# A change to a kernel

A Trainium2 kernel in Tile for eight cores. Each change is traced through the code before it is run; then its result is given, and at the end why.

## The inputs

From the reference program:

~~~python
kernel_name = 'mk_conv_preact_d4_conv_nchw512_r2_dc5b54'
~~~

The reference program's inputs, by name, type and shape, before any split over the cores:

~~~text
x: bfloat16 [32, 256, 28, 28]
L0_conv_gate_w: bfloat16 [8, 256]
L0_conv_gate_b: bfloat16 [8]
L0_conv_expert_w: bfloat16 [8, 256, 256]
L1_conv_dw_w: bfloat16 [256, 1, 3, 3]
L1_conv_dw_b: bfloat16 [256]
L1_conv_bn1_g: bfloat16 [256]
L1_conv_bn1_b: bfloat16 [256]
L1_conv_bn1_m: bfloat16 [256]
L1_conv_bn1_v: bfloat16 [256]
L1_conv_pw_w: bfloat16 [256, 256, 1, 1]
L1_conv_pw_b: bfloat16 [256]
L1_conv_bn2_g: bfloat16 [256]
L1_conv_bn2_b: bfloat16 [256]
L1_conv_bn2_m: bfloat16 [256]
L1_conv_bn2_v: bfloat16 [256]
L2_conv_Wqkv: bfloat16 [256, 768]
L2_conv_bqkv: bfloat16 [768]
L2_conv_Wln: bfloat16 [256, 256]
L2_conv_bln: bfloat16 [256]
~~~

## The kernel

This version passes the check below.

~~~python
import numpy as np
import ml_dtypes
import concourse.tile as tile
from concourse import mybir
BF = mybir.dt.bfloat16
F32 = mybir.dt.float32
AF = mybir.ActivationFunctionType
OP = mybir.AluOpType
AX = mybir.AxisListType
NBIG = 16
NI = 4
HW = 784
P = 128
def input_shard_spec():
    return {"x": (("core_a", "core_b", "hbm"), None, None, None)}
def kernel(tc, ins, outs):
    nc = tc.nc
    V, S, G, T = nc.vector, nc.scalar, nc.gpsimd, nc.tensor
    out = outs[0]
    x = ins["x"]
    ident_np = np.eye(P, dtype=np.float32).astype(ml_dtypes.bfloat16)
    grp = np.zeros((P, P), np.float32)
    for i in range(0, P, 8):
        grp[i:i + 8, i:i + 8] = 1.0 / (8 * HW)
    ident_d = nc.inline_tensor(ident_np, name="c_ident")
    grp_d = nc.inline_tensor(grp, name="c_grp")
    with tc.sbuf_pool(name="cst", bufs=1) as cst, \
         tc.sbuf_pool(name="wk", bufs=2) as wk, \
         tc.sbuf_pool(name="sml", bufs=4) as sml, tc.sbuf_pool(name="rcvp", bufs=1) as rcvp, \
         tc.psum_pool(name="ps", bufs=3) as pp, \
         tc.psum_pool(name="pss", bufs=2) as pps:
        ppt = pps
        xs = []
        for i in range(NI):
            xt = cst.tile([P, 2, HW], BF, name=f"x{i}")
            xs.append(xt)
        def load_x(i, eng):
            eng.dma_start(out=xs[i][:], in_=x[i].rearrange("(k p) h w -> p k (h w)", p=P))
        load_x(0, nc.sync)
        grp_t = cst.tile([P, P], F32, name="grp_t")
        nc.scalar.dma_start(out=grp_t[:], in_=grp_d[:])
        ident = cst.tile([P, P], BF, name="ident")
        nc.scalar.dma_start(out=ident[:], in_=ident_d[:])
        gw = cst.tile([8, 256], BF, name="gw")
        nc.scalar.dma_start(out=gw[:], in_=ins["L0_conv_gate_w"][:, :])
        gbr = cst.tile([1, 8], BF, name="gbr")
        nc.scalar.dma_start(out=gbr[:], in_=ins["L0_conv_gate_b"][:].rearrange("(o k) -> o k", o=1))
        ew = cst.tile([P, 8, 2, 256], BF, name="ew")
        ewr = ins["L0_conv_expert_w"][:, :, :].rearrange("k (c p) i -> p k c i", p=P)
        for c in range(2):
            nc.sync.dma_start(out=ew[:, 4 * c:4 * c + 4], in_=ewr[:, 4 * c:4 * c + 4])
        load_x(1, nc.sync)
        dww = cst.tile([P, 2, 9], BF, name="dww")
        nc.gpsimd.dma_start(out=dww[:], in_=ins["L1_conv_dw_w"][:, :, :, :].rearrange("(k p) a b c -> p k (a b c)", p=P))
        pvn = ["L1_conv_dw_b", "L1_conv_bn1_g", "L1_conv_bn1_b", "L1_conv_bn1_m", "L1_conv_bn1_v",
               "L1_conv_pw_b", "L1_conv_bn2_g", "L1_conv_bn2_b", "L1_conv_bn2_m", "L1_conv_bn2_v", "L2_conv_bln"]
        pvb = cst.tile([P, len(pvn) + 3, 2], BF, name="pvb")
        for j, n in enumerate(pvn):
            nc.gpsimd.dma_start(out=pvb[:, j, :], in_=ins[n][:].rearrange("(k p) -> p k", p=P))
        nj = len(pvn)
        nc.gpsimd.dma_start(out=pvb[:, nj:nj + 3, :], in_=ins["L2_conv_bqkv"][:].rearrange("(j k p) -> p j k", p=P, k=2))
        pww = cst.tile([P, 2, 256], BF, name="pww")
        nc.sync.dma_start(out=pww[:], in_=ins["L1_conv_pw_w"][:, :, :, :].rearrange("(c p) i a b -> p c (i a b)", p=P))
        wqkv = cst.tile([P, 2, 768], BF, name="wqkv")
        nc.sync.dma_start(out=wqkv[:], in_=ins["L2_conv_Wqkv"][:, :].rearrange("(c p) o -> p c o", p=P))
        wln = cst.tile([P, 2, 256], BF, name="wln")
        nc.sync.dma_start(out=wln[:], in_=ins["L2_conv_Wln"][:, :].rearrange("(c p) o -> p c o", p=P))
        bkr = cst.tile([1, 256], BF, name="bkr")
        nc.sync.dma_start(out=bkr[:], in_=ins["L2_conv_bqkv"][256:512].rearrange("(o k) -> o k", o=1))
        load_x(2, nc.sync)
        load_x(3, nc.sync)
        ones_f = cst.tile([P, P], F32, name="ones_f")
        V.memset(ones_f[:], 1.0)
        ones_b = cst.tile([P, P], BF, name="ones_b")
        V.memset(ones_b[:], 1.0)
        eps_t = cst.tile([P, 1], F32, name="eps_t")
        V.memset(eps_t[:], 1e-5)
        zer = cst.tile([P, 64], BF, name="zer")
        V.memset(zer[:], 0.0)
        ks_t = cst.tile([P, 8], F32, name="ks_t")
        for j in range(8):
            V.memset(ks_t[:, j:j + 1], float(j + 1))
        def ps2(rows=P):
            t = pp.tile([P, 2, 512], F32, name="mm", tag="mm")
            return t
        def psm(shape):
            t = pps.tile([P, 512], F32, name="sm", tag="sm")
            return t[:shape[0], :shape[1]]
        def st(shape, name, dt=F32):
            return sml.tile(shape, dt, name=name)
        def gn(stats):
            ps = psm([P, 4])
            T.matmul(ps, lhsT=grp_t[:], rhs=stats[:], start=True, stop=True)
            mv = st([P, 4], "mv")
            V.tensor_copy(mv[:], ps)
            var = st([P, 2], "var")
            V.tensor_tensor(var[:], mv[:, 0:2], mv[:, 0:2], OP.mult)
            V.tensor_tensor(var[:], mv[:, 2:4], var[:], OP.subtract)
            sd = st([P, 2], "sd")
            S.activation(sd[:], var[:], AF.Sqrt, bias=eps_t[:])
            a = st([P, 2], "a")
            V.reciprocal(a[:], sd[:])
            b = st([P, 2], "b")
            V.scalar_tensor_tensor(b[:], mv[:, 0:2], -1.0, a[:], OP.mult, OP.mult)
            return a, b, mv
        def interior(t, k):
            return t[:, k, 1:29, 2:30]
        def int4(t, k):
            return t[:, k, 1:29, 2:30].rearrange("p (u r) c -> p u r c", u=2)
        def pshalf4(ps):
            return ps[:, :, 0:392].rearrange("p u (r c) -> p u r c", c=28)
        def split2(t):
            v = t[:, 0:514]
            import copy
            ap = v[:, 0:256].rearrange("p (c n) -> p c n", c=2)
            return strided(ap, 386)
        def strided(ap, step):
            l = [list(d) for d in ap.ap]
            l[1][0] = step
            return type(ap)(tensor=ap.tensor, offset=ap.offset, ap=l)
        def border(t, m):
            for k in range(2):
                G.tensor_scalar(t[:, k, 0:30:29, 1:31], zer[:, 0:60].rearrange("p (a b) -> p a b", a=2), m[:, k:k + 1], None, OP.add)
                G.tensor_scalar(t[:, k, 1:29, 1:31:29], zer[:, 0:56].rearrange("p (a b) -> p a b", b=2), m[:, k:k + 1], None, OP.add)
        def junkt():
            return wk.tile([P, HW], BF, name="junk", bufs=2)
        def big(name, shape):
            n = int(np.prod(shape[1:]))
            t = wk.tile([P, 1920], BF, name=name, tag="big", bufs=NBIG)
            v = t[:shape[0], 0:n]
            if len(shape) == 3:
                return v.rearrange("p (a b) -> p a b", a=shape[1])
            return v.rearrange("p (a b c) -> p a b c", a=shape[1], b=shape[2])
        gwT = cst.tile([P, 2, 8], F32, name="gwT")
        gbf = cst.tile([1, 8], F32, name="gbf")
        def setup0():
            for c in range(2):
                pt = pps.tile([P, 512], BF, name="smb", tag="sm")
                T.transpose(pt[:, 0:8], gw[:, c * P:(c + 1) * P], ident[0:8, 0:8])
                V.tensor_copy(gwT[:, c, :], pt[:, 0:8])
            V.tensor_copy(gbf[:], gbr[:])
        def stage0(i, env):
            xt = xs[i]
            stt = st([P, 4], "stats0")
            bst = st([P, 2, 2, 6], "bst")
            bag = st([P, 2, 2], "bag")
            for k in range(2):
                for u in range(2):
                    V.bn_stats(bst[:, k, u, :], xt[:, k, u * 392:(u + 1) * 392])
                V.bn_aggr(bag[:, k, :], bst[:, k, :, :])
            V.tensor_scalar(stt[:, 0:2], bag[:, :, 0], float(HW), None, OP.mult)
            V.tensor_tensor(stt[:, 2:4], bag[:, :, 0], bag[:, :, 0], OP.mult)
            V.tensor_tensor(stt[:, 2:4], stt[:, 2:4], bag[:, :, 1], OP.add)
            V.tensor_scalar(stt[:, 2:4], stt[:, 2:4], float(HW), None, OP.mult)
            a, b, mv = gn(stt)
            pl = st([P, 2], "pl")
            V.tensor_tensor(pl[:], stt[:, 0:2], a[:], OP.mult)
            V.scalar_tensor_tensor(pl[:], pl[:], 1.0 / HW, b[:], OP.mult, OP.add)
            plb = wk.tile([P, 2, P], F32, name="plb")
            for k in range(2):
                V.tensor_scalar(plb[:, k, :], ones_f[:], pl[:, k:k + 1], None, OP.mult)
            pz = psm([P, 8])
            T.matmul(pz, lhsT=plb[:, 0, :], rhs=gwT[:, 0, :], start=True, stop=False)
            T.matmul(pz, lhsT=plb[:, 1, :], rhs=gwT[:, 1, :], start=False, stop=False)
            T.matmul(pz, lhsT=ones_f[0:1, :], rhs=gbf[0:1, :], start=False, stop=True)
            z = st([P, 8], "z")
            V.tensor_copy(z[:], pz)
            zs = st([P, 8], "zs")
            V.max(zs[:], z[:])
            cum = st([P, 8], "cum")
            V.tensor_tensor_scan(cum[:], ones_f[:, 0:8], zs[:], 0.0, OP.mult, OP.add)
            kz = st([P, 8], "kz")
            V.tensor_tensor(kz[:], zs[:], ks_t[:], OP.mult)
            sup = st([P, 8], "sup")
            nk = st([P, 1], "nk")
            V.scalar_tensor_tensor(sup[:], kz[:], 1.0, cum[:], OP.add, OP.is_gt, accum_out=nk[:])
            sz = st([P, 8], "sz")
            ck = st([P, 1], "ck")
            V.tensor_tensor_reduce(sz[:], sup[:], zs[:], 1.0, 0.0, OP.mult, OP.add, accum_out=ck[:])
            rn = st([P, 1], "rn")
            V.reciprocal(rn[:], nk[:])
            tau = st([P, 1], "tau")
            V.tensor_scalar(tau[:], ck[:], -1.0, rn[:], OP.add, OP.mult)
            g = st([P, 8], "g")
            V.tensor_scalar(g[:], z[:], tau[:], 0.0, OP.subtract, OP.max)
            gI = wk.tile([P, 8, P], BF, name="gI")
            for j in range(8):
                V.tensor_scalar(gI[:, j, :], ident[:], g[:, j:j + 1], None, OP.mult)
            pw_ = ps2()
            weT = wk.tile([P, 2, 256], BF, name="weT")
            for ic in range(2):
                for oc in range(2):
                    for j in range(8):
                        T.matmul(pw_[:, ic, oc * P:(oc + 1) * P], lhsT=ew[:, j, oc, ic * P:(ic + 1) * P],
                                 rhs=gI[:, j, :], start=(j == 0), stop=(j == 7))
                S.activation(weT[:, ic, :], pw_[:, ic, 0:256], AF.Identity, scale=a[:, ic:ic + 1])
            yield
            nm = st([P, 2], "nm", BF)
            V.tensor_scalar(nm[:], mv[:, 0:2], -1.0, None, OP.mult)
            pb = psm([P, 2])
            for oc in range(2):
                for ic in range(2):
                    T.matmul(pb[:, oc:oc + 1], lhsT=weT[:, ic, oc * P:(oc + 1) * P], rhs=nm[:, ic:ic + 1],
                             start=(ic == 0), stop=(ic == 1))
            bias = st([P, 2], "bias0")
            V.tensor_copy(bias[:], pb)
            x1p = env["x1p"] = big("x1p", [P, 2, 30, 32])
            st1 = st([P, 4], "stats1")
            for oc in range(2):
                ps = ps2()
                for ic in range(2):
                    for u in range(2):
                        T.matmul(ps[:, u, 0:392], lhsT=weT[:, ic, oc * P:(oc + 1) * P],
                                 rhs=xt[:, ic, u * 392:(u + 1) * 392], start=(ic == 0), stop=(ic == 1))
                V.scalar_tensor_tensor(int4(x1p, oc), pshalf4(ps), bias[:, oc:oc + 1],
                                       xt[:, oc, :].rearrange("p (u r c) -> p u r c", u=2, c=28),
                                       OP.add, OP.add, accum_out=st1[:, oc:oc + 1])
                S.activation(junkt()[:].rearrange("p (r c) -> p r c", c=28), interior(x1p, oc), AF.Square,
                             accum_out=st1[:, 2 + oc:3 + oc])
            env["st1"] = st1
            yield
        dwD = cst.tile([P, 18, P], BF, name="dwD")
        pwT = cst.tile([P, 2, 256], BF, name="pwT")
        pv = cst.tile([P, nj + 3, 2], F32, name="pv")
        cc = cst.tile([P, 8, 2], F32, name="cc")
        DWT = float(np.nextafter(np.float32(4.0), np.float32(0)))
        PWT = float(np.nextafter(np.float32(0.001), np.float32(0)))
        def setup1():
            dwf = cst.tile([P, 2, 9], F32, name="dwf")
            V.tensor_copy(dwf[:], dww[:])
            for k in range(2):
                for t in range(9):
                    V.tensor_scalar(dwD[:, k * 9 + t, :], ident[:], dwf[:, k, t:t + 1], None, OP.mult)
            for ic in range(2):
                pt = pps.tile([P, 512], BF, name="smb", tag="sm")
                for oc in range(2):
                    T.transpose(pt[:, oc * P:(oc + 1) * P], pww[:, oc, ic * P:(ic + 1) * P], ident[:])
                V.tensor_copy(pwT[:, ic, :], pt[:, 0:256])
            V.tensor_copy(pv[:], pvb[:])
            dwb, g1, b1, m1, v1, pwb, g2, b2, m2, v2 = [pv[:, j, :] for j in range(10)]
            sd = cst.tile([P, 2, 2], F32, name="sd12")
            S.activation(sd[:, 0, :], v1, AF.Sqrt, bias=eps_t[:])
            S.activation(sd[:, 1, :], v2, AF.Sqrt, bias=eps_t[:])
            V.reciprocal(sd[:], sd[:])
            V.tensor_tensor(cc[:, 0, :], sd[:, 0, :], g1, OP.mult)
            V.tensor_tensor(cc[:, 3, :], sd[:, 1, :], g2, OP.mult)
            sm_ = cst.tile([P, 2], F32, name="dwsum")
            V.tensor_reduce(sm_[:], dwf[:], AX.X, OP.add)
            V.tensor_tensor(cc[:, 1, :], cc[:, 0, :], sm_[:], OP.mult)
            V.tensor_tensor(cc[:, 2, :], dwb, m1, OP.subtract)
            V.tensor_tensor(cc[:, 2, :], cc[:, 2, :], cc[:, 0, :], OP.mult)
            V.tensor_tensor(cc[:, 2, :], cc[:, 2, :], b1, OP.add)
            V.tensor_tensor(cc[:, 4, :], pwb, m2, OP.subtract)
            V.tensor_tensor(cc[:, 4, :], cc[:, 4, :], cc[:, 3, :], OP.mult)
            V.tensor_tensor(cc[:, 4, :], cc[:, 4, :], b2, OP.add)
            V.tensor_scalar(cc[:, 5, :], cc[:, 4, :], -PWT, None, OP.add)
        def stage1(i, env):
            st1 = env["st1"]
            x1p = env["x1p"]
            a, b, mv = gn(st1)
            border(x1p, mv)
            s1 = st([P, 2], "s1")
            V.tensor_tensor(s1[:], a[:], cc[:, 0, :], OP.mult)
            bb = st([P, 2], "bb")
            V.tensor_tensor(bb[:], b[:], cc[:, 1, :], OP.mult)
            V.tensor_tensor(bb[:], bb[:], cc[:, 2, :], OP.add)
            bt = st([P, 2], "bt")
            V.tensor_scalar(bt[:], bb[:], -DWT, None, OP.add)
            h = big("h", [P, 2, HW])
            ind = st([P, 2], "ind")
            for k in range(2):
                ps = ps2()
                for t in range(9):
                    dy, dx = t // 3, t % 3
                    for u in range(2):
                        T.matmul(ps[:, u, 0:392], lhsT=dwD[:, k * 9 + t, :],
                                 rhs=x1p[:, k, 14 * u + dy:14 * u + dy + 14, 1 + dx:29 + dx],
                                 start=(t == 0), stop=(t == 8))
                S.activation(junkt()[:].rearrange("p (u n) -> p u n", u=2), ps[:, :, 0:392], AF.Relu,
                             bias=bt[:, k:k + 1], scale=s1[:, k:k + 1], accum_out=ind[:, k:k + 1])
                S.activation(h[:, k, :].rearrange("p (u n) -> p u n", u=2), ps[:, :, 0:392], AF.Relu,
                             bias=bb[:, k:k + 1], scale=s1[:, k:k + 1])
            yield
            msk = st([P, 2], "msk")
            V.tensor_scalar(msk[:], ind[:], 0.0, None, OP.is_gt)
            pwm = wk.tile([P, 2, 256], BF, name="pwm")
            for k in range(2):
                V.tensor_scalar(pwm[:, k, :], pwT[:, k, :], msk[:, k:k + 1], None, OP.mult)
            ind2 = st([P, 2], "ind2")
            msk2 = st([P, 2], "msk2")
            r = big("r", [P, 2, HW])
            x2 = big("x2", [P, 2, HW])
            st2 = st([P, 4], "stats2")
            for oc in range(2):
                ps = ps2()
                for k in range(2):
                    for u in range(2):
                        T.matmul(ps[:, u, 0:392], lhsT=pwm[:, k, oc * P:(oc + 1) * P],
                                 rhs=h[:, k, u * 392:(u + 1) * 392], start=(k == 0), stop=(k == 1))
                S.activation(junkt()[:].rearrange("p (u n) -> p u n", u=2), ps[:, :, 0:392], AF.Relu,
                             bias=cc[:, 5, oc:oc + 1], scale=cc[:, 3, oc:oc + 1], accum_out=ind2[:, oc:oc + 1])
                S.activation(r[:, oc, :].rearrange("p (u n) -> p u n", u=2), ps[:, :, 0:392], AF.Relu,
                             bias=cc[:, 4, oc:oc + 1], scale=cc[:, 3, oc:oc + 1])
                V.tensor_scalar(msk2[:, oc:oc + 1], ind2[:, oc:oc + 1], 0.0, None, OP.is_gt)
                V.scalar_tensor_tensor(x2[:, oc, :].rearrange("p (r c) -> p r c", c=28),
                                       r[:, oc, :].rearrange("p (r c) -> p r c", c=28), msk2[:, oc:oc + 1],
                                       interior(x1p, oc), OP.mult, OP.add, accum_out=st2[:, oc:oc + 1])
                S.activation(junkt()[:], x2[:, oc, :], AF.Square, accum_out=st2[:, 2 + oc:3 + oc])
            env["x2"], env["st2"] = x2, st2
            yield
        wq = cst.tile([P, 2, 256], BF, name="wq")
        wkv = cst.tile([P, 2, 512], BF, name="wkv")
        wvT = cst.tile([P, 2, 256], BF, name="wvT")
        bqc = cst.tile([P, 2], F32, name="bqc")
        bkc = cst.tile([1, 256], BF, name="bkc")
        bvl = cst.tile([P, 256], F32, name="bvl")
        bout = cst.tile([P, 2], F32, name="bout")
        def setup2():
            rs = cst.tile([P, 2, 2], F32, name="rs")
            V.tensor_reduce(rs[:], wqkv[:, :, 0:512].rearrange("p c (j o) -> p c j o", j=2), AX.X, OP.add)
            V.tensor_scalar(rs[:], rs[:], 1.0 / 256, None, OP.mult)
            for c in range(2):
                V.tensor_scalar(wq[:, c, :], wqkv[:, c, 0:256], rs[:, c, 0:1], None, OP.subtract)
                V.tensor_scalar(wkv[:, c, 0:128], wqkv[:, c, 384:512], rs[:, c, 1:2], None, OP.subtract)
                V.tensor_scalar(wkv[:, c, 128:256], wqkv[:, c, 256:384], rs[:, c, 1:2], None, OP.subtract)
            for d in range(2):
                pt = pps.tile([P, 512], BF, name="smb", tag="sm")
                for c in range(2):
                    T.transpose(pt[:, c * P:(c + 1) * P], wqkv[:, c, 512 + d * P:512 + (d + 1) * P], ident[:])
                V.tensor_copy(wvT[:, d, :], pt[:, 0:256])
            for c in range(2):
                ps = psm([P, 256])
                for d in range(2):
                    T.matmul(ps, lhsT=wvT[:, d, c * P:(c + 1) * P], rhs=wln[:, d, :], start=(d == 0), stop=(d == 1))
                V.tensor_copy(wkv[:, c, 256:512], ps)
            bvb = cst.tile([P, 2, P], BF, name="bvb")
            for d in range(2):
                V.tensor_scalar(bvb[:, d, :], ones_b[:], pv[:, nj + 2, d:d + 1], None, OP.mult)
            ps = psm([P, 256])
            for d in range(2):
                T.matmul(ps, lhsT=bvb[:, d, :], rhs=wln[:, d, :], start=(d == 0), stop=(d == 1))
            V.tensor_copy(bvl[:], ps)
            ps = psm([P, 2])
            for e in range(2):
                for d in range(2):
                    T.matmul(ps[:, e:e + 1], lhsT=wln[:, d, e * P:(e + 1) * P], rhs=pvb[:, nj + 2, d:d + 1],
                             start=(d == 0), stop=(d == 1))
            V.tensor_tensor(bout[:], ps, pv[:, 10, :], OP.add)
            ps = psm([P, 2])
            T.matmul(ps, lhsT=ones_f[:], rhs=pv[:, nj, :], start=True, stop=True)
            bm = cst.tile([P, 3], F32, name="bm")
            V.tensor_reduce(bm[:, 0:1], ps, AX.X, OP.add)
            V.tensor_scalar(bm[:, 0:1], bm[:, 0:1], -1.0 / 256, None, OP.mult)
            V.tensor_scalar(bqc[:], pv[:, nj, :], bm[:, 0:1], None, OP.add)
            V.tensor_reduce(bm[0:1, 1:2], bkr[:], AX.X, OP.add)
            V.tensor_scalar(bm[0:1, 1:2], bm[0:1, 1:2], -1.0 / 256, None, OP.mult)
            V.tensor_scalar(bkc[0:1, 0:128], bkr[0:1, 128:256], bm[0:1, 1:2], None, OP.add)
            V.tensor_scalar(bkc[0:1, 128:256], bkr[0:1, 0:128], bm[0:1, 1:2], None, OP.add)
        def stage2(i, env):
            x2, st2 = env["x2"], env["st2"]
            a, b, mv = gn(st2)
            xn = big("xn", [P, 2, HW])
            for k in range(2):
                V.tensor_scalar(xn[:, k, :], x2[:, k, :], a[:, k:k + 1], b[:, k:k + 1], OP.mult, OP.add)
            kvr = wk.tile([112, 7, 514], BF, name="kvr")
            G.memset(kvr[:, :, 384:386], 1.0)
            k2 = big("k2", [112, 7, 256])
            k2s = st([112, 8], "k2s")
            for t in range(7):
                ps = ppt.tile([112, 512], F32, name="tk", tag="sm")
                T.matmul(ps[:], lhsT=xn[:, 0, t * 112:(t + 1) * 112], rhs=wkv[:, 0, :], start=True, stop=False)
                T.matmul(ps[:, 0:256], lhsT=ones_b[0:1, 0:112], rhs=bkc[0:1, :], start=False, stop=False,
                         skip_group_check=True)
                T.matmul(ps[:], lhsT=xn[:, 1, t * 112:(t + 1) * 112], rhs=wkv[:, 1, :], start=False, stop=True)
                S.activation(k2[:, t, :], ps[:, 0:256], AF.Square, accum_out=k2s[:, t:t + 1])
                V.tensor_copy(kvr[:, t, 128:384], ps[:, 256:512])
            rk = st([112, 8], "rk")
            V.tensor_scalar(rk[:, 0:7], k2s[:, 0:7], 1e-7, None, OP.add)
            V.reciprocal(rk[:, 0:7], rk[:, 0:7])
            for t in range(7):
                V.tensor_scalar(split2(kvr[:, t, :]), k2[:, t, :].rearrange("p (c n) -> p c n", c=2),
                                rk[:, t:t + 1], None, OP.mult)
            q2 = big("q2", [P, 2, HW])
            q4 = big("q4", [P, 2, HW])
            for c in range(2):
                ps = ps2()
                for ci in range(2):
                    for u in range(2):
                        T.matmul(ps[:, u, 0:392], lhsT=wq[:, ci, c * P:(c + 1) * P],
                                 rhs=xn[:, ci, u * 392:(u + 1) * 392], start=(ci == 0), stop=(ci == 1))
                S.activation(q2[:, c, :].rearrange("p (u n) -> p u n", u=2), ps[:, :, 0:392], AF.Square,
                             bias=bqc[:, c:c + 1])
                V.tensor_tensor(q4[:, c, :], q2[:, c, :], q2[:, c, :], OP.mult)
            pq = psm([112, 8])
            for t in range(7):
                for c in range(2):
                    T.matmul(pq[:, t:t + 1], lhsT=q4[:, c, t * 112:(t + 1) * 112], rhs=ones_b[:, 0:1],
                             start=(c == 0), stop=(c == 1))
            sq = st([112, 8], "sq")
            S.activation(sq[:, 0:7], pq[:, 0:7], AF.Sqrt)
            V.tensor_scalar(sq[:, 0:7], sq[:, 0:7], 1e-19, None, OP.max)
            V.reciprocal(sq[:, 0:7], sq[:, 0:7])
            rqb = wk.tile([112, 7, P], BF, name="rqb")
            for t in range(7):
                V.tensor_scalar(rqb[:, t, :], ones_b[0:112, :], sq[:, t:t + 1], None, OP.mult)
            ps = ps2()
            for t in range(7):
                T.matmul(ps[:, t // 4, (t % 4) * 112:(t % 4 + 1) * 112], lhsT=rqb[:, t, :], rhs=ident[0:112, 0:112],
                         start=True, stop=True)
            rq = wk.tile([P, HW], BF, name="rq")
            S.activation(rq[:, 0:448], ps[:, 0, 0:448], AF.Identity)
            S.activation(rq[:, 448:784], ps[:, 1, 0:336], AF.Identity)
            for c in range(2):
                V.tensor_tensor(q2[:, c, :], q2[:, c, :], rq[:], OP.mult)
            yield
            ps = ps2()
            for t in range(7):
                T.matmul(ps[:, 0, 0:386], lhsT=kvr[:, t, 386:514], rhs=kvr[:, t, 128:514], start=(t == 0), stop=(t == 6))
                T.matmul(ps[:, 1, 0:385], lhsT=kvr[:, t, 0:128], rhs=kvr[:, t, 0:385], start=(t == 0), stop=(t == 6))
            offs = [(258, 0, 256), (0, 128, 384)]
            nsq = st([P, 2], "nsq")
            kvf = wk.tile([P, 2, 256], F32, name="kvf")
            kvw = wk.tile([P, 2, 256], BF, name="kvw")
            csum = st([P, 2], "csum")
            jk2 = wk.tile([P, P], F32, name="jk2")
            for c in range(2):
                d0, v0, s0 = offs[c]
                V.tensor_tensor_reduce(jk2[:], ps[:, c, d0:d0 + P], ident[:], 1.0, 0.0, OP.mult, OP.add,
                                       accum_out=nsq[:, c:c + 1])
                V.tensor_copy(csum[:, c:c + 1], ps[:, c, s0:s0 + 1])
                V.scalar_tensor_tensor(kvf[:, c, :], bvl[:], csum[:, c:c + 1], ps[:, c, v0:v0 + 256], OP.mult, OP.add)
            cn = st([P, 2], "cn")
            S.activation(cn[:], nsq[:], AF.Sqrt)
            V.tensor_scalar(cn[:], cn[:], 1e-12, 28.0, OP.max, OP.mult)
            V.reciprocal(cn[:], cn[:])
            for c in range(2):
                V.tensor_scalar(kvw[:, c, :], kvf[:, c, :], cn[:, c:c + 1], None, OP.mult)
            x3p = env["x3p"] = big("x3p", [P, 2, 30, 32])
            st3 = st([P, 4], "stats3")
            for e in range(2):
                ps = ps2()
                for c in range(2):
                    for u in range(2):
                        T.matmul(ps[:, u, 0:392], lhsT=wkv[:, c, 256 + e * P:256 + (e + 1) * P],
                                 rhs=xn[:, c, u * 392:(u + 1) * 392], start=(c == 0), stop=False)
                for c in range(2):
                    for u in range(2):
                        T.matmul(ps[:, u, 0:392], lhsT=kvw[:, c, e * P:(e + 1) * P],
                                 rhs=q2[:, c, u * 392:(u + 1) * 392], start=False, stop=(c == 1))
                V.scalar_tensor_tensor(int4(x3p, e), pshalf4(ps), bout[:, e:e + 1],
                                       x2[:, e, :].rearrange("p (u r c) -> p u r c", u=2, c=28),
                                       OP.add, OP.add, accum_out=st3[:, e:e + 1])
                S.activation(junkt()[:].rearrange("p (r c) -> p r c", c=28), interior(x3p, e), AF.Square,
                             accum_out=st3[:, 2 + e:3 + e])
            env["st3"] = st3
            yield
        og = cst.tile([P, NI, 2, HW], BF, name="og")
        def stage3(i, env):
            st3 = env["st3"]
            x3p = env["x3p"]
            a, b, mv = gn(st3)
            border(x3p, mv)
            a9 = st([P, 2], "a9")
            V.tensor_scalar(a9[:], a[:], 1.0 / 9, None, OP.mult)
            vs = big("vs", [P, 2, 28, 32])
            for k in range(2):
                E = V if i == NI - 1 else G
                E.tensor_tensor(vs[:, k, :, 1:31], x3p[:, k, 0:28, 1:31], x3p[:, k, 1:29, 1:31], OP.add)
                E.tensor_tensor(vs[:, k, :, 1:31], vs[:, k, :, 1:31], x3p[:, k, 2:30, 1:31], OP.add)
                ps = ps2()
                for dx in range(3):
                    for u in range(2):
                        T.matmul(ps[:, u, 0:392], lhsT=ident[:], rhs=vs[:, k, 14 * u:14 * u + 14, 1 + dx:29 + dx],
                                 start=(dx == 0), stop=(dx == 2))
                tmp = wk.tile([P, HW], BF, name="tmpo")
                S.activation(tmp[:].rearrange("p (u n) -> p u n", u=2), ps[:, :, 0:392], AF.Identity,
                             bias=b[:, k:k + 1], scale=a9[:, k:k + 1])
                V.tensor_tensor(og[:, i, k, :].rearrange("p (r c) -> p r c", c=28),
                                tmp[:].rearrange("p (r c) -> p r c", c=28), interior(x3p, k), OP.add)
        def send(i):
            rcv = rcvp.tile([P, 8, 2 * HW], BF, name="rcv")
            with tc.collective(replica_groups=[list(range(8))], shared_outs=[rcv[:]], sems=1) as ccx:
                (sem,) = ccx.sems
                inc = ccx.remote_dma_broadcast_einops(rcv[:], og[:, i].rearrange("p k n -> p (k n)"), remote_sem=sem, repeat="R p f -> S p R f")
                ccx.wait_inc(sem, inc, acquire=[rcv[:]])
            ov = out[:, :, :, :].rearrange("(r i) (k p) h w -> i r p k (h w)", i=NI, p=P)
            for r in range(8):
                nc.sync.dma_start(out=ov[i, r], in_=rcv[:, r].rearrange("p (k n) -> p k n", k=2))
        def image(i):
            env = {}
            if i == 0:
                setup0()
            yield from stage0(i, env)
            if i == 0:
                setup1()
            yield from stage1(i, env)
            if i == 0:
                setup2()
            yield from stage2(i, env)
            stage3(i, env)
            send(i)
            yield
        gens = [image(i) for i in range(NI)]
        LAG = 2
        step = 0
        live = set(range(NI))
        while live:
            for i in range(NI):
                if i in live and step >= LAG * i:
                    try:
                        next(gens[i])
                    except StopIteration:
                        live.discard(i)
            step += 1
~~~

## The check

Each version is built for the chip and then run in the instruction-level simulator with its race detector on. The run must end, and the outputs must be finite and agree with the reference within bounds. A version can fail by a data race, a semaphore race, a deadlock, NaN or inf, wrong values, a read of memory that it has not written, or a refusal by the build. The simulator fills memory that was never written with NaN and refuses most reads of bytes that still belong to an earlier tile. Tile gives a tile its slot at its first write; tiles of one tag take their slots in the order in which the code first writes them, while other ready work may be reordered; a deadlock over slots is found when the kernel is built.

## Change 1, to the kernel above

~~~diff
--- before.py
+++ after.py
@@ -501,7 +501,7 @@
             send(i)
             yield
         gens = [image(i) for i in range(NI)]
-        LAG = 2
+        LAG = 0
         step = 0
         live = set(range(NI))
         while live:
~~~

### Trace

1. The diff has one hunk: `LAG = 2` becomes `LAG = 0`. No tile, shape, DMA, semaphore or bank index changes. The test `step >= LAG * i` is now true for all i at step 0, so the order in which the four generators emit code changes. That affects tags whose tiles live across a `yield`: pools `wk` (bufs=2; `big` has 16), `sml` (4), `ps` tag `mm` (3) and `pss` tag `sm` (2).

2. Emission order by hand. Each image has seven segments: s0 and s1 (stage0), s2 and s3 (stage1), s4 and s5 (stage2), s6 (stage3 and send). Before the change, step 4 runs image 0 s4, image 1 s2, image 2 s0, so neighbours are two segments apart. After it, step k emits s_k of images 0, 1, 2, 3 in turn. The setups still come at image 0 in s0, s2 and s4, ahead of their users.

3. Does `big` overflow 16 slots? s1 makes 4 `x1p`, s2 makes 4 `h`, and s3 makes 4 `r` and 4 `x2`: 16 in all. At the end of s3 only 4 `x2` live. s4 leaves 4 `xn` and 4 `q2`, with `k2` and `q4` passing, about 14 at most. s5 starts from 12 and adds one `x3p` per image while freeing three. No overflow.

4. Do the `sml` tiles fit four slots? `mv` (s0 to s1), `stats1` (s1 to s2), `ind` (s2 to s3), `stats2` (s3 to s4) and `stats3` (s5 to s6) each have four live instances, one per image. The next `mv` comes in s2, after `V.tensor_scalar(nm[:], mv[:, 0:2], ...)` of every image. These close at exactly four.

5. `weT = wk.tile([P, 2, 256], BF, name="weT")` has two slots, is written in s0 and read in s1. `weT` of image 2 must wait for s1 of image 0, which is emitted later. Is that a cycle? `pw_` of images 2 and 3 are written without `weT` and hold two of three `mm` slots until their `S.activation(weT...)`. The third `mm` slot serves `ps` of image 0 s1, for oc 0 and then oc 1. Its `pb` in `sm` follows `gn` and `pz` of image 3, which are released by `V.tensor_copy` and need no `weT`. So `weT` 0 can be released and the work can be reordered past the wait. This place survives, on a single spare bank pair.

6. `kvr = wk.tile([112, 7, 514], BF, name="kvr")` also has two slots. It is first written by `G.memset(kvr[:, :, 384:386], 1.0)` in s4, and last read in s5 by `T.matmul(ps[:, 0, 0:386], lhsT=kvr[:, t, 386:514], ...)`. Images 0 and 1 take both slots in step 4. The memset of image 2 waits for the s5 matmuls of image 0, which are emitted in step 5. Can those be pulled forward as in step 5 of this trace?

7. Their destination is a `ps2()` tile of tag `mm`. In code order it comes after every `mm` tile of s4 of images 2 and 3, among them image 2's two q tiles and the tile filled by `lhsT=rqb[:, t, :]`. First writes in a tag keep code order, so the `rqb` tile of image 2 must be written first.

8. What does that write need? `rqb` comes from `sq`, and `sq` from `S.activation(sq[:, 0:7], pq[:, 0:7], AF.Sqrt)`. `pq = psm([112, 8])` is of tag `sm`. Ahead of it in `sm` stand image 2's seven `tk` tiles (`ppt = pps`, `tag="sm"`), with two slots. The t=0 and t=1 matmuls need only `xn`, `wkv`, `bkc` and `ones_b` and can run. Each `tk` is released only after `V.tensor_copy(kvr[:, t, 128:384], ps[:, 256:512])`, which writes `kvr` of image 2 and has no slot to write. So t=0 and t=1 hold both `sm` slots, t=2 cannot be written, and `pq` is behind t=6.

9. The loop closes: `kvr` 2 waits for release of `kvr` 0; that waits for image 0's s5 matmuls; those wait in `mm` behind image 2's `rqb` tile; that waits for `pq` 2; that waits in `sm` behind `tk` 2; and `tk` 2 waits for `kvr` 2. The third `mm` slot does not help, since the obstacle is tag order. No reordering of ready work breaks this.

10. Remaining places, briefly. `rq`, `rqb`, `kvf`, `kvw`, `pwm`, `plb`, `gI` and `tmpo` live within one segment. `rcv` with bufs=1 is used by sends in order i=0..3 in s6, as before, and `og` has its own index i.

11. Weighing: the `weT` wait is survivable, the `kvr` cycle is not and holds on every schedule. It concerns slots, so it should be found while the kernel is being built, before any value or race can matter. The forecast is a deadlock.

Verdict before the run: it deadlocks (chance of passing: 4 in 100).

### Result

The version deadlocked.

~~~text
concourse.bass_interp.DeadlockException: Deadlock detected!
Tile kvr_1485 (needed by I-1486, InstMemset from kernel.py::366) is waiting for a slot of tag 'kvr' (without tag= or offset=, a tile's tag is its name) of pool 'wk' (bufs=2); all of that tag's slots are held by kvr_1229, kvr_1357.
Tile tk_1501 (needed by I-1502, InstMatmult from kernel.py::371) is waiting for a slot of tag 'sm' of pool 'pss' (bufs=2); all of that tag's slots are held by tk_1489, tk_1495.
If the tiles on a line above must be live at the same time, raise bufs= for their tag or give some of them another tag.
Core 0, ins I-1503, InstMatmult from kernel.py::372 deadlocked waiting for instruction I-1502, InstMatmult from kernel.py::371 to start in instruction I-1503
Core 0, ins I-1504, InstMatmult from kernel.py::374 deadlocked waiting for instruction I-1503, InstMatmult from kernel.py::372 to start in instruction I-1504
Core 0, ins I-1504, InstMatmult from kernel.py::374 deadlocked waiting for instruction I-1502, InstMatmult from kernel.py::371 to start in instruction I-1504
Core 0, ins I-1505, InstActivation from kernel.py::375 deadlocked waiting for instruction I-1504, InstMatmult from kernel.py::374 to complete in instruction I-1505
Core 0, ins I-1505, InstActivation from kernel.py::375 deadlocked waiting for instruction I-1503, InstMatmult from kernel.py::372 to complete in instruction I-1505
Core 0, ins I-1506, InstTensorCopy from kernel.py::376 deadlocked waiting for instruction I-1505, InstActivation from kernel.py::375 to complete in instruction I-1506
Core 0, ins I-1506, InstTensorCopy from kernel.py::376 deadlocked waiting for instruction I-1504, InstMatmult from kernel.py::374 to complete in instruction I-1506
Core 0, ins I-1508, InstMatmult from kernel.py::371 deadlocked waiting for instruction I-1502, InstMatmult from kernel.py::371 to start in instruction I-1508
[cut]
~~~

## Trying a fix

Steps 6 to 9 found it: `kvr_1485` is image 2's, `kvr_1229` and `kvr_1357` images 0 and 1's; `tk_1489` and `tk_1495` hold both `sm` slots ahead of `tk_1501`. The repair needs four `kvr` slots, since step 4 of the emission leaves four tiles live; `weT` already gets through.

~~~diff
--- before.py
+++ after.py
@@ -363,5 +363,5 @@
             for k in range(2):
                 V.tensor_scalar(xn[:, k, :], x2[:, k, :], a[:, k:k + 1], b[:, k:k + 1], OP.mult, OP.add)
-            kvr = wk.tile([112, 7, 514], BF, name="kvr")
+            kvr = wk.tile([112, 7, 514], BF, name="kvr", bufs=4)
             G.memset(kvr[:, :, 384:386], 1.0)
             k2 = big("k2", [112, 7, 256])
~~~

Each image gets its own `kvr` slot, so every `tk` can be copied out and the `sm` and `mm` orders advance into s5. The two added slots cost about 14,400 bytes per partition; a hand count goes from about 190,000 to 204,600 against roughly 213,000 usable. That total is the main risk. The `big` tag peaks near 14 of 16, and the sends keep their order. A hidden fault in s5 or s6 looks less likely than a pass. Chance of passing: 87 in 100.

The patched version passed the check.

The run confirms that four `kvr` slots let the build finish with `LAG = 0` kept, and that the space suffices; the hand totals themselves were not printed, and the patched version was not run on a chip. The patch cures the fault and adds no order. It gives up two more slots of 7 × 514 × 2 = 7,196 bytes per partition. `weT`, also written before a `yield` and read after it, still has two slots for four images.

## Why change 1 failed

The rule that decides the case is from the check's text: tiles of one tag are first written in code order, so a releasing instruction that itself needs a later slot cannot be brought forward past a blocked one. Before the change `LAG = 2` protected these lines: image 0's `kvr` reads fell in step 5 and image 1's memset in step 6, so no two `kvr` were ever live in code order.

On a chip. The build stops while the instructions are being ordered, so no program exists and nothing reaches a chip.

The trace in hindsight. Steps 6 to 9 decided it, and the message confirms the `kvr` and `sm` ends. The `mm` link of steps 7 and 9 is not named in the printed lines but follows from code order.

Step 1 is false in listing "`ps` tag `mm` (3) and `pss` tag `sm` (2)" among "tags whose tiles live across a `yield`": no tile of either crosses one, and each is last read in the segment that writes it. What changes for them is only the order of first writes. Step 6 names the first of the two s5 matmuls as the last read of `kvr`; the last is the one below it, `T.matmul(ps[:, 1, 0:385], lhsT=kvr[:, t, 0:128], ...)`, which changes nothing in the cycle.

Step 5's doubt about `weT` is settled: ordering got as far as image 2's `tk` matmuls, whose `xn` descends from its `weT`, and the patched version passes with `weT` still at two slots. The patched version's pass also bears out steps 3 and 4 on `big` and `sml`, and step 10 on the tags it lists, since none of those counts was changed.

To carry over. When a change alters how generators interleave, count for each tag how many tiles are written before a `yield` and read after it, and compare with `bufs`. Where the count is over, follow the releasing instruction through the code order of its other tags, as `mm` and `sm` here, to see whether it can still go ahead.
